# A change to a kernel

A Trainium2 kernel in Tile for eight cores. Each change is traced through the code before it is run; then its result is given, and at the end why.

## The inputs

From the reference program:

~~~python
kernel_name = 'mk_prb_d1_jaxref_r8_1e1753'
~~~

The reference program's inputs, by name, type and shape, before any split over the cores:

~~~text
L0_attn_X: bfloat16 [2, 2048, 128]
L0_attn_Wq: bfloat16 [4, 128, 128]
L0_attn_Wk: bfloat16 [4, 128, 128]
L0_attn_Wv: bfloat16 [4, 128, 128]
L0_attn_Wg: bfloat16 [4, 128, 128]
L0_attn_Wo: bfloat16 [4, 128, 128]
L0_attn_W1: bfloat16 [4, 128, 256]
L0_attn_W2: bfloat16 [4, 256, 128]
L0_attn_ln_scale: bfloat16 [128]
L0_attn_ln_bias: bfloat16 [128]
L0_attn_gn_scale: bfloat16 [4, 128]
L0_attn_gn_bias: bfloat16 [4, 128]
L0_ffn_wg: bfloat16 [128, 8]
L0_ffn_W1: bfloat16 [8, 128, 512]
L0_ffn_b1: bfloat16 [8, 512]
L0_ffn_W2: bfloat16 [8, 512, 128]
L0_ffn_b2: bfloat16 [8, 128]
~~~

## The kernel

This version passes the check below. Parts that the changes do not touch are left out, as marked.

~~~python
import numpy as np
import ml_dtypes
from concourse import mybir
import concourse.bass as bass
F32 = mybir.dt.float32
F16 = mybir.dt.float16
I32 = mybir.dt.int32
BF = mybir.dt.bfloat16
ALU = mybir.AluOpType
ACT = mybir.ActivationFunctionType
AX = mybir.AxisListType
L, D, F, H, DH = 4, 128, 256, 8, 16
E, FE = 8, 512
EPS = 1e-5
CAP = int(4096 / 8 * 1.25) + 1
SLOTS = 128
NB, U = 4, 2
NU = NB // U
MAGIC = float(0x5F3759DF)
def input_shard_spec():
    return {"L0_attn_X": ("core_a", ("core_b", "hbm"), None)}
def _tables():
# ... lines 23 to 29 left out
    for c in range(8):
        pos = (np.arange(512) + 512 * (c % 4)).astype(f32)
        ang = (pos[:, None] * inv[None, :]).astype(f32)
        cs, sn = np.cos(ang), np.sin(ang)
        cc = np.repeat(cs, 2, axis=1)
        sg = np.stack([-sn, sn], axis=-1).reshape(512, DH)
        for i, (g, s) in enumerate(((gq, 1.0), (gk, -1.0))):
            tc_ = (g[:, :, None] * cc[:, None, :]).reshape(NB, 128, D)
            ts_ = (g[:, :, None] * s * sg[:, None, :]).reshape(NB, 128, D)
            rot[c, :, i, 0] = tc_.transpose(1, 0, 2)
# ... lines 40 to 47 left out
    for i in range(4):
        cb[:, 4, 32 * i:32 * i + 32] = pp[:, None] == 4 * qq[None, :] + i
    cf = np.zeros((8, 128, 80), f32)
    for c in range(8):
        for r in range(8):
            if r // 4 == c // 4 and r < c:
                cf[c, :, r] = (gam ** (512.0 * (c - r)))[hh]
            if r < c:
                cf[c, :, 8 + r] = 1.0
        cf[c, :, 16] = (hh % 2) == 0
        cf[c, :, 17] = (hh % 2) == 1
        cf[c, :, 18:26] = 8 - np.arange(8)
        cf[c, :, 26:34] = np.arange(128)[:, None] + 128 * np.arange(8)[None, :]
        cf[c, :, 34:42] = 128 * np.arange(8)
        cf[c, :, 48:80] = (hh % 2)[:, None] == (np.arange(32) // DH)[None, :]
    dwt = np.zeros((8, 128, 8, 128), f32)
    for c in range(8):
        for r in range(8):
            dwt[c, :, r] = np.diag(cf[c, :, r])
    sel = np.zeros((8, 8, 128), f32)
    for e in range(8):
        sel[e, e] = 1.0
    bf = ml_dtypes.bfloat16
    return rot.astype(bf), cb.astype(bf), cf, sel.astype(bf), dwt.astype(bf)
def kernel(tc, ins, outs):
    nc = tc.nc
# ... lines 74 to 80 left out
    I = {k[3:]: v for k, v in ins.items()}
    V, A, P, T, S = nc.vector, nc.scalar, nc.gpsimd, nc.tensor, nc.sync
    grp = [list(range(8))]
    with tc.sbuf_pool(name="const", bufs=1) as cp, tc.sbuf_pool(name="work", bufs=2) as wp, \
            tc.psum_pool(name="px", bufs=1) as px:
        def mm(o, lhsT, rhs, start, stop=True):
            return T.matmul(o, lhsT=lhsT, rhs=rhs, start=start, stop=stop, skip_group_check=True)
        x = cp.tile([128, NB, D], BF, name="x")
        S.dma_start(out=x[:], in_=I["attn_X"][0].rearrange("(j p) d -> p j d", p=128))
        cb = cp.tile([128, 5, 128], BF, name="cb")
        vecb = cp.tile([128, 2 + 2 * L], BF, name="vecb")
        wqkv = cp.tile([128, L, 384], BF, name="wqkv")
        wg = cp.tile([128, L, D], BF, name="wg")
        wo = cp.tile([128, L, D], BF, name="wo")
        w1 = cp.tile([128, L, F], BF, name="w1")
        w2 = cp.tile([128, L, 2, D], BF, name="w2")
        rot = cp.tile([128, 2, 2, NB, 128], BF, name="rot")
        cf = cp.tile([128, 80], F32, name="cf")
        wgm = cp.tile([128, E], BF, name="wgm")
        sel_t = cp.tile([128, E, 128], BF, name="sel")
        b1_t = cp.tile([128, FE], BF, name="b1r")
        b2_t = cp.tile([128, D], BF, name="b2r")
# ... lines 103 to 106 left out
        w1m = cp.tile([128, E, FE], BF, name="w1m")
        w2m = cp.tile([128, E, 4, D], BF, name="w2m")
        pid = S.partition_id()
        def ld(eng, dst, src):
            eng.dma_start(out=dst, in_=src)
        def ld_l(eng, dst, name, ls):
            eng.dma_start(out=dst, in_=I["attn_" + name][ls].rearrange("l d f -> d l f"))
        dw = cp.tile([128, 8, 128], BF, name="dw")
# ... lines 115 to 142 left out
        def late_loads():
            for g in range(2):
                es = slice(4 * g, 4 * g + 4)
                ld(S, w1m[:, es], I["ffn_W1"][es].rearrange("e d f -> d e f"))
            for g in range(2):
                es = slice(4 * g, 4 * g + 4)
                ld(S, w2m[:, es], I["ffn_W2"][es].rearrange("e (c p) d -> p e c d", c=4))
        ident, tri, bdm, ones, perm = (cb[:, i] for i in range(5))
        wtab, prior, par, keyc, pcol, e128 = (cf[:, a:b] for a, b in ((0, 8), (8, 16), (16, 18), (18, 26), (26, 34), (34, 42)))
        par32 = cf[:, 48:80]
        LAT = {"PE": 190, "ACT": 170, "DVE": 150, "POOL": 90, "NET": 0, "IN": 0}
        FULL = 0.64
        SELF = {"PE": 0, "ACT": 170, "DVE": 115, "POOL": 90, "NET": 0, "IN": 0}
        class Plan:
            def __init__(self):
                self.ops, self.wr, self.rd, self.alts = [], {}, {}, {}
            def op(self, eng, cost, fn, r=(), w=(), at=None, tail=0, alt=()):
                i = len(self.ops)
                deps = set()
                for t in r:
                    deps.add(self.wr[t])
                for t in w:
                    if t in self.wr:
                        deps.add(self.wr[t])
                    deps.update(self.rd.get(t, ()))
                for t in r:
                    self.rd.setdefault(t, []).append(i)
                for t in w:
                    self.wr[t] = i
                    self.rd[t] = []
                banks = [t for t in (*r, *w) if t == "m" or t[0] in ("w", "bb", "X")]
                self.ops.append([eng, cost, fn, deps - {i}, at, tail, banks])
                if alt:
                    self.alts[i] = [(eng, cost, fn), *alt]
# ... lines 177 to 290 left out
            def emit(self):
                for i in self.order():
                    if self.ops[i][2] is not None:
                        self.ops[i][2]()
        plan = Plan()
        tiles = {}
        def tl(key, shape, dt, bufs=2):
            if key not in tiles:
                nm = "_".join(str(q) for q in (key[0],) + tuple(key[2:]))
                tiles[key] = wp.tile(shape, dt, name=nm, tag=nm, bufs=bufs)
            return tiles[key]
        def op(eng, cost, fn, r=(), w=(), at=None, tail=0, alt=()):
            plan.op(eng, cost, fn, r, w, at, tail, alt)
        def copy_op(n, dst, src, r, w, eng="ACT"):
            ways = [("ACT", act(n), lambda: A.activation(dst(), src, ACT.Copy)), ("DVE", vps(n), lambda: V.tensor_copy(dst(), src))]
            if eng == "DVE":
                ways.reverse()
            op(*ways[0], r=r, w=w, alt=ways[1:])
        def act(n, ptr=0, sb=0):
            return 51 + 0.833 * n + 93 * ptr + 43 * sb
        def vps(n, ptr=0):
            return 68 + 1.04 * n + 60 * ptr
        def vbf(n):
            return 68 + 0.52 * n
        nhalf = cp.tile([128, NB], F32, name="nhalf")
        zz = cp.tile([128, 256], BF, name="zz")
        warm = cp.tile([128, 1], F32, name="warm")
        st = cp.tile([128, NB, 6], F32, name="st0")
        mv = cp.tile([128, NB, 2], F32, name="mv0")
        ve = cp.tile([128, NB], F32, name="ve0")
        r0 = cp.tile([128, NB], F32, name="r0")
        v01 = cp.tile([128, NB], F32, name="v01")
        r01 = cp.tile([128, NB], F32, name="r01")
        xh0 = cp.tile([128, NB, D], BF, name="xh0")
        vec = cp.tile([128, 2 + 2 * L], F32, name="vec")
        lns, lnb = vec[:, 0:1], vec[:, 1:2]
        iota_i = cp.tile([128, E * SLOTS], I32, name="iota_i")
        iota = cp.tile([128, E * SLOTS], F16, name="iota")
        wv = wqkv[:, :, 256:384].rearrange("p l (h v) -> p l h v", h=H)
        vm = cp.tile([128, L, H], F32, name="vm")
        wos = cp.tile([128, L, 2, D], BF, name="wos")
        wsum = cp.tile([128, L, 2], F32, name="wsum")
        wrow = cp.tile([128, L, 4], BF, name="wrow")
        w2s = cp.tile([128, L, 2], F32, name="w2s")
        wot = cp.tile([128, L, 2, D], F32, name="wot")
        xn = cp.tile([128, NB, D], BF, name="xn")
        base = cp.tile([128, NB, D], F32, name="base")
        mean = [cp.tile([128, U], F32, name=f"mean{u}") for u in range(NU)]
        xt = [px.tile([128, U, D], F32, name=f"xres{u}") for u in range(NU)]
        xres = [t[:] for t in xt]
        bb = [px.tile([128, 512], F32, name=f"bb{u}") for u in range(NU)]
        wb = [px.tile([128, 512], F32, name=f"wb{i}") for i in range(3)]
        mb = px.tile([128, 512], F32, name="mb")
        wn = [0]
        W = U * 128
        G = U * H
        def bank():
            wn[0] += 1
            i = wn[0] % 3
            return wb[i], ("w", i)
        for t, at in (("x", 2900), ("cb", 4000), ("ln", 4500), ("Wk", 4900), ("Wv0", 4500), ("Wq", 5200), ("rotk", 6000), ("rotq", 6800), ("cf", 7100),
                      ("Wg", 7400), ("Wo", 7600), ("gn", 8300), ("dw", 9000), ("W1", 9300), ("W2", 9700), ("wgm", 9800), ("WL", 14500), ("bs", 15500), ("WM", 30000)):
# ... lines 353 to 360 left out
            op("POOL", 976, lambda: P.tensor_copy(iota[:], iota_i[:]), r=["iota_i"], w=["iota"])
# ... lines 362 to 366 left out
            op("DVE", 71, lambda: V.tensor_scalar(v01[:], mv[:, :, 1], 1.0 + EPS, EPS * EPS, ALU.mult, ALU.add), r=mvs, w=["v01"])
            for u in range(NU):
                js = slice(U * u, U * u + U)
                op("POOL", 664, lambda js=js: P.tensor_tensor(r01[:, js], v01[:, js], nhalf[:, js], ALU.pow), r=["v01", "nhalf"], w=[("r01", u)])
            op("DVE", 71, lambda: V.tensor_scalar(ve[:], mv[:, :, 1], EPS, None, ALU.add), r=mvs, w=["ve"])
            op("POOL", 983, lambda: P.tensor_tensor(r0[:], ve[:], nhalf[:], ALU.pow), r=["ve", "nhalf"], w=["r0"])
            op("DVE", 70, lambda: V.tensor_copy(vec[:, 0:2], vecb[:, 0:2]), r=["ln"], w=["lnv"])
            op("DVE", 71, lambda: V.tensor_scalar(vec[:, 2:2 + L], vecb[:, 2:2 + L], 0.5 * 0.375, None, ALU.mult), r=["gn"], w=["gnv0"])
            op("DVE", 71, lambda: V.tensor_scalar(vec[:, 2 + L:], vecb[:, 2 + L:], 0.5, None, ALU.mult), r=["gn"], w=["gnv1"])
            for j in range(NB):
                op("DVE", 223, lambda j=j: V.tensor_scalar(xh0[:, j], x[:, j], mv[:, j, 0:1], r01[:, j:j + 1], ALU.subtract, ALU.mult),
                   r=[("r01", j // U), ("mv", j)], w=[("xh0", j)])
            for j in range(NB):
                op("DVE", 323, lambda j=j: V.tensor_scalar(xres[j // U][:, j % U], x[:, j], mv[:, j, 0:1], r0[:, j:j + 1], ALU.subtract, ALU.mult),
                   r=["r0"], w=[("X", j // U)])
            for u in range(NU):
                copy_op(256, lambda u=u: xn[:, U * u:U * u + U], xres[u], [("X", u)], [("xn", u)])
        def prep_v(l):
            wvt = "Wv0" if l == 0 else "WL"
            op("DVE", 202, lambda: V.tensor_reduce(vm[:, l], wv[:, l], axis=AX.X, op=ALU.add), r=[wvt], w=[("vm", l)])
            e, n, c = ("DVE", V, 202) if l == 0 else ("POOL", P, 400)
            op(e, 73 if l == 0 else 180, lambda: n.tensor_scalar(vm[:, l], vm[:, l], 1.0 / DH, None, ALU.mult), r=[("vm", l)], w=[("vm", l)])
            op(e, c, lambda: n.tensor_tensor(wv[:, l], wv[:, l], vm[:, l].unsqueeze(2).to_broadcast([128, H, DH]), ALU.subtract), r=[("vm", l), wvt], w=[("wv", l)])
        def prep_o(l):
            wt, w2t = ("Wo", "W2") if l == 0 else ("WL", "WL")
            for k in range(2):
                op("ACT", 390, lambda k=k: A.activation(wot[:, l, k], wo[:, l], ACT.Copy, scale=vec[:, 2 + k * L + l:3 + k * L + l], accum_out=wsum[:, l, k:k + 1]),
                   r=[wt, f"gnv{k}"], w=[("wot", l, k)])
            e, n = ("DVE", V) if l == 0 else ("POOL", P)
            big, small = (335, 70) if l == 0 else (800, 180)
            ts = [("wot", l, 0), ("wot", l, 1)]
            op(e, small, lambda: n.tensor_scalar(wsum[:, l], wsum[:, l], 1.0 / D, None, ALU.mult), r=ts, w=[("wsum", l)])
            op(e, big, lambda: n.tensor_tensor(wos[:, l], wot[:, l], wsum[:, l].unsqueeze(2).to_broadcast([128, 2, D]), ALU.subtract), r=ts + [("wsum", l)], w=[("wos", l)])
            op(e, small, lambda: n.tensor_copy(wrow[:, l, 0:2], wsum[:, l]), r=[("wsum", l)], w=[("wrow", l)])
            if l < L - 1:
                for k in range(2):
                    def f(k=k):
                        wj = wp.tile([128, D], BF, name="wj")
                        A.activation(wj[:], w2[:, l, k], ACT.Copy, accum_out=w2s[:, l, k:k + 1])
                    op("ACT", 293, f, r=[w2t], w=[("w2s", l, k)])
                ts2 = [("w2s", l, 0), ("w2s", l, 1)]
                op(e, small, lambda: n.tensor_scalar(w2s[:, l], w2s[:, l], 1.0 / D, None, ALU.mult), r=ts2, w=[("w2m", l)])
                op(e, big, lambda: n.tensor_tensor(w2[:, l], w2[:, l], w2s[:, l].unsqueeze(2).to_broadcast([128, 2, D]), ALU.subtract), r=[("w2m", l)], w=[("w2c", l)])
                op(e, small, lambda: n.tensor_copy(wrow[:, l, 2:4], w2s[:, l]), r=[("w2m", l), ("wrow", l)], w=[("wrow2", l)])
        def rms(l, u, n):
            X, key = xres[u], (l, u, n)
            ss = ("ss",) + key
            op("DVE", 198, lambda: V.bn_stats(tl(("s6", l, n, u), [128, 6], F32)[:], X[:, 0]), r=[("X", u)], w=[("s6",) + key])
            op("ACT", 251, lambda: A.activation(tl(("sj", l, n, u), [128, D], BF)[:], X[:, 1], ACT.Square, scale=float(D) ** -0.5,
                                                accum_out=tl(("ss", l, n, u), [128, U, 2], F32)[:, 1, 1:2]), r=[("X", u)], w=[ss + (1,)])
            op("DVE", 75, lambda: V.bn_aggr(tl(("ss", l, n, u), [128, U, 2], F32)[:, 0], tiles["s6", l, n, u][:]), r=[("s6",) + key], w=[ss + (0,)])
            op("DVE", 70, lambda: V.tensor_scalar(tl(("v1", l, n, u), [128, U], F32)[:], tiles["ss", l, n, u][:, :, 1], EPS, None, ALU.add), r=[ss + (0,), ss + (1,)], w=[("v1",) + key])
            op("POOL", 664, lambda: P.tensor_tensor(tl(("rr", l, n, u), [128, U], F32)[:], tiles["v1", l, n, u][:], nhalf[:, 0:U], ALU.pow), r=[("v1",) + key], w=[("rr",) + key])
            def xa():
                for i in range(U):
                    A.activation(tl(("xh", l, n, u), [128, U, D], BF)[:, i], X[:, i], ACT.Copy, scale=tiles["rr", l, n, u][:, i:i + 1])
            op("DVE", 335, lambda: V.tensor_tensor(tl(("xh", l, n, u), [128, U, D], BF)[:], X, tiles["rr", l, n, u][:].unsqueeze(2).to_broadcast([128, U, D]), ALU.mult),
               r=[("X", u), ("rr",) + key], w=[("xh",) + key], alt=[("ACT", 502, xa)])
        def transposed(l, u, n, src, rt, tp, tok):
            key = (l, u, n)
            def f():
                tb, xh = tp.bitcast(BF), src()
                for i in range(U):
                    T.transpose(tb[:, 128 * i:128 * i + 128], xh[:, i], ident)
            op("PE", 214, f, r=rt + ["cb"], w=[tok])
            def lt():
                return tl(("lnT", l, n, u), [128, W], BF)[:], tp.bitcast(BF)[:, 0:W]
            def ga():
                t, p = lt()
                A.activation(t, p, ACT.Identity, bias=lnb, scale=lns)
            def gd():
                t, p = lt()
                V.tensor_scalar(t, p, lns, lnb, ALU.mult, ALU.add)
            ways = [("ACT", 451, ga), ("DVE", 319, gd)]
            if u == 1:
                ways.reverse()
            op(*ways[0], r=[tok, "lnv", "table"], w=[("lnT",) + key], alt=ways[1:])
        def rotate(pool, i, l, u, dep):
            js = slice(U * u, U * u + U)
            def fa(n):
                n.tensor_tensor(tl(("ra", l, i, u), [128, U, 128], BF)[:], tiles["qkv", l, u][:, :, 128 * i:128 * i + 128], rot[:, i, 0, js], ALU.mult)
            def fb(n):
                src = tiles["qkv", l, u][:, :, 128 * i:128 * i + 128].rearrange("p j (a s) -> p j a s", s=2)[:, :, :, ::-1]
                n.tensor_tensor(tl(("rb", l, i, u), [128, U, 128], BF)[:].rearrange("p j (a s) -> p (j a) s", s=2), src,
                                rot[:, i, 1, js].rearrange("p j (a s) -> p (j a) s", s=2), ALU.mult)
            after = [("sent", l)] if i == 0 else []
            for nm, f in (("ra", fa), ("rb", fb)):
                ways = [("DVE", 202, lambda f=f: f(V)), ("POOL", 625, lambda f=f: f(P))]
                if pool:
                    ways.reverse()
                op(*ways[0], r=[dep, "rotk" if i == 1 else "rotq"] + after, w=[(nm, i, l, u)], alt=ways[1:] if i == 0 else ())
        def qkv_t(l, u):
            return tl(("qkv", l, u), [128, U, 384], BF)
        def rr_(l, i, u):
            return tiles["ra", l, i, u], tiles["rb", l, i, u]
        def layer_a(l):
            tqs, wvt = [], ("wv", l)
            wk, wq, wgt = ("Wk", "Wq", "Wg") if l == 0 else ("WL",) * 3
            for u in range(NU):
                if l:
                    rms(l, u, 0)
                tqs.append(bank())
            for u in range(NU):
                tq, tok = tqs[u]
                if l == 0:
# ... lines 472 to 476 left out
                def fkv(u=u, kv=kv):
                    for i in range(U):
                        mm(kv[:, i], tiles["lnT", l, 0, u][:, 128 * i:128 * i + 128], wqkv[:, l, 128:384], True)
                op("PE", 430, fkv, r=[("lnT", l, u, 0), wk, wvt], w=[("bb", u)])
                copy_op(256, lambda u=u: qkv_t(l, u)[:, :, 128:256], kv[:, :, 0:128], [("bb", u)], [("k", l, u)])
                rotate(False, 1, l, u, ("k", l, u))
                copy_op(256, lambda u=u: qkv_t(l, u)[:, :, 256:384], kv[:, :, 128:256], [("bb", u)], [("v", l, u)])
                def fq(u=u, tq=tq):
                    for i in range(U):
                        mm(tq[:, 128 * i:128 * i + 128], tiles["lnT", l, 0, u][:, 128 * i:128 * i + 128], wqkv[:, l, 0:128], True)
                op("PE", 214, fq, r=[("lnT", l, u, 0), wq], w=[tok])
                copy_op(256, lambda u=u: qkv_t(l, u)[:, :, 0:128], tq[:, 0:W].rearrange("p (j f) -> p j f", j=U), [tok], [("q", l, u)])
            sp, spt = bank()
            for u in range(NU):
                def fs(u=u):
                    for g in range(4):
                        rows = slice(32 * g, 32 * g + 32)
                        for i in range(U):
                            for a in range(2):
                                mm(sp[rows, 384:416], rr_(l, 1, u)[a][:, i, rows], qkv_t(l, u)[:, i, 256 + 32 * g:288 + 32 * g],
                                   u == 0 and i == 0 and a == 0, u == NU - 1 and i == U - 1 and a == 1)
                op("PE", 150, fs, r=[("ra", 1, l, u), ("rb", 1, l, u), ("v", l, u)], w=[spt])
            op("DVE", 102, lambda: V.tensor_tensor(tl(("se", l), [128, 32], BF)[:], sp[:, 384:416], par32, ALU.mult), r=[spt, "cf"], w=[("se", l)])
            op("POOL", 100, lambda: send(l, 0, exch[l][2][:], tiles["se", l][:], True), r=[("se", l), ("open", l)] + (["cnt_sent"] if l == 1 else []), w=[("sent", l)])
            op("NET", 2300, None, r=[("sent", l)], w=[("ev", l)])
            for u in range(NU):
                rotate(u == 0, 0, l, u, ("q", l, u))
            for b in range(NB - 1):
                def fp(b=b):
                    for g in range(4):
                        rows = slice(32 * g, 32 * g + 32)
                        for i in range(b + 1):
                            for a in range(2):
                                mm(sp[rows, 32 * b:32 * b + 32], rr_(l, 1, i // U)[a][:, i % U, rows], qkv_t(l, i // U)[:, i % U, 256 + 32 * g:288 + 32 * g],
                                   b == 0 and i == 0 and a == 0, i == b and a == 1)
                op("PE", 110 + 30 * b, fp, r=[t for u in range(NU) for t in (("ra", 1, l, u), ("rb", 1, l, u), ("v", l, u))], w=[spt])
            op("DVE", 469, lambda: V.tensor_tensor(tl(("sm", l), [128, NB - 1, 128], BF)[:].rearrange("p b (g f) -> p b g f", g=4),
                                                   sp[:, 0:96].rearrange("p (b f) -> p b f", b=NB - 1).unsqueeze(2).to_broadcast([128, NB - 1, 4, 32]),
                                                   bdm.rearrange("p (g f) -> p g f", g=4).unsqueeze(1).to_broadcast([128, NB - 1, 4, 32]), ALU.mult), r=[spt], w=[("sm", l)])
            for u in (1, 0):
                def ft(i_, c, u=u):
                    for i in range(U):
                        for a in range(2):
                            mm(bb[u][:, c + 128 * i:c + 128 * i + 128], rr_(l, i_, u)[a][:, i], ident, a == 0, a == 1)
                op("PE", 430, lambda ft=ft: ft(1, W), r=[("ra", 1, l, u), ("rb", 1, l, u)], w=[("bb", u)])
                for e in range(2):
                    def ka(u=u, e=e):
                        A.activation(tl(("kT", l, u), [128, 2, W], BF)[:, e], bb[u][:, W:2 * W], ACT.Copy, scale=par[:, e:e + 1])
                    def kd(u=u, e=e):
                        V.tensor_scalar(tl(("kT", l, u), [128, 2, W], BF)[:, e], bb[u][:, W:2 * W], par[:, e:e + 1], None, ALU.mult)
                    ways = [("ACT", 358, ka), ("DVE", 392, kd)]
                    if e == 1:
                        ways.reverse()
                    op(*ways[0], r=[("bb", u), "cf"], w=[(f"kT{e}", l, u)], alt=ways[1:])
                op("PE", 430, lambda ft=ft: ft(0, 0), r=[("ra", 0, l, u), ("rb", 0, l, u)], w=[("bb", u)])
                copy_op(256, lambda u=u: tl(("qT", l, u), [128, W], BF)[:], bb[u][:, 0:W], [("bb", u)], [("qT", l, u)])
            for u in (1, 0):
                for g in range(4):
                    at, tok = (bb[u], ("bb", u)) if g == 0 else bank()
                    rows = slice(32 * g, 32 * g + 32)
                    def fa(u=u, at=at, rows=rows):
                        kT, qT = tiles["kT", l, u], tiles["qT", l, u]
                        for i in range(U):
                            for e in range(2):
                                c = 256 * i + 128 * e
                                mm(at[:, c:c + 128], kT[rows, e, 128 * i:128 * i + 128], qT[rows, 128 * i:128 * i + 128], True)
                    op("PE", 115, fa, r=[("kT0", l, u), ("kT1", l, u), ("qT", l, u)], w=[tok], tail=300)
                    av = at[:].rearrange("p (a n) -> p a n", n=128)
                    am = ("am", l, g, u)
                    if (g + u) % 2 == 0:
                        op("DVE", 602, lambda am=am, av=av: V.tensor_tensor(tl(am, [128, 2 * U, 128], BF)[:], av, tri.unsqueeze(1).to_broadcast([128, 2 * U, 128]), ALU.mult), r=[tok], w=[am])
                    else:
                        ar = ("ar", l, g, u)
                        op("ACT", 478, lambda ar=ar, av=av: A.activation(tl(ar, [128, 2 * U, 128], BF)[:], av, ACT.Copy), r=[tok], w=[ar])
                        op("POOL", 579, lambda am=am, ar=ar: P.affine_select(tl(am, [128, 2 * U, 128], BF)[:], tiles[ar][:], pattern=[[0, 2 * U], [1, 128]],
                                                                            compare_op=ALU.is_ge, fill=0.0, base=0, channel_multiplier=-1), r=[ar], w=[am])
            for u in (1, 0):
                def fav(u=u, g0=0, g1=2):
                    y = bb[u]
                    for i in range(U):
                        j = U * u + i
                        if g0 == 0:
                            if j:
                                mm(y[:, 128 * i:128 * i + 128], tiles["qT", l, u][:, 128 * i:128 * i + 128], tiles["sm", l][:, j - 1], i == 0, False)
                            else:
                                mm(y[:, 0:16], tiles["am", l, 0, 0][:, 0], qkv_t(l, 0)[:, 0, 256:272], True, False)
                    for g in range(g0, g1):
                        for i in range(U):
                            for e in range(2):
                                h = 2 * g + e
                                if u == 0 and i == 0 and h == 0:
                                    continue
                                mm(y[:, 128 * i + 16 * h:128 * i + 16 * h + 16], tiles["am", l, g, u][:, 2 * i + e], qkv_t(l, u)[:, i, 256 + 16 * h:272 + 16 * h], False, False)
                op("PE", 430, lambda fav=fav: fav(), r=[("am", l, g, u) for g in range(2)] + [("sm", l), ("qT", l, u), ("v", l, u)], w=[("bb", u)])
                op("PE", 220, lambda fav=fav: fav(g0=2, g1=4), r=[("am", l, g, u) for g in range(2, 4)] + [("v", l, u)], w=[("bb", u)])
            for u in range(NU):
                gp, tok = bank()
                op("PE", 213, lambda u=u, gp=gp: mm(gp[:, 0:W], wg[:, l], tiles["lnT", l, 0, u][:], True), r=[("lnT", l, u, 0), wgt], w=[tok])
                op("ACT", 264, lambda u=u, gp=gp: A.activation(tl(("th", l, u), [128, W], BF)[:], gp[:, 0:W], ACT.Tanh, scale=0.5), r=[tok, "table"], w=[("th", l, u)])
                op("DVE", 335, lambda u=u, gp=gp: V.scalar_tensor_tensor(tl(("gT", l, u), [128, W], BF)[:], tiles["th", l, u][:], 1.0, gp[:, 0:W], ALU.add, ALU.mult),
                   r=[tok, ("th", l, u)], w=[("gT", l, u)])
        def layer_b(l):
            w1t = "W1" if l == 0 else "WL"
            s0p, tok = bank()
            def f0():
                for r in range(8):
                    mm(s0p[:, 0:32], dw[:, r], exch[l][2][:, r], r == 0, r == 7)
            op("PE", 230, f0, r=[("ev", l), "dw"], w=[tok])
            op("DVE", 202, lambda: V.tensor_tensor(tl(("s0", l), [128, 128], BF)[:].rearrange("p (g f) -> p g f", g=4), s0p[:, 0:32].unsqueeze(1).to_broadcast([128, 4, 32]),
                                                   bdm.rearrange("p (g f) -> p g f", g=4), ALU.mult), r=[tok], w=[("s0", l)])
            if l < L - 1:
                op("POOL", 60, lambda: open_exchange(l + 1), r=[("ev", l), ("sent", l)], w=[("open", l + 1)])
            for u in range(NU):
                y, X, bt, xt_ = bb[u], xres[u], ("bb", u), ("X", u)
                k = (l, u)
                def fy(u=u, y=y):
                    for i in range(U):
                        sl = slice(128 * i, 128 * i + 128)
                        mm(y[:, sl], tiles["qT", l, u][:, sl], tiles["s0", l][:], False)
                op("PE", 214, fy, r=[("s0", l), ("qT", l, u)], w=[bt])
                op("ACT", 264, lambda u=u, y=y: A.activation(tl(("sq", l, u), [128, W], F32)[:], y[:, 0:W], ACT.Square), r=[bt], w=[("sq",) + k])
                def tn(nm, u=u):
                    return tl((nm, l, u), [128, G], F32)
                op("DVE", 335, lambda u=u, tn=tn: V.tensor_reduce(tn("gv")[:], tiles["sq", l, u][:].rearrange("p (a v) -> p a v", v=DH), axis=AX.X, op=ALU.add), r=[("sq",) + k], w=[("gv",) + k])
                op("DVE", 77, lambda tn=tn: V.tensor_scalar(tn("gv")[:], tn("gv")[:], 1.0 / DH, EPS, ALU.mult, ALU.add), r=[("gv",) + k], w=[("gv",) + k])
                op("DVE", 77, lambda tn=tn: V.tensor_scalar(tn("gy")[:].bitcast(I32), tn("gv")[:].bitcast(I32), -0.5, MAGIC, ALU.mult, ALU.add), r=[("gv",) + k], w=[("gy",) + k])
                op("DVE", 85, lambda tn=tn: V.tensor_tensor(tn("gt")[:], tn("gy")[:], tn("gy")[:], ALU.mult), r=[("gy",) + k], w=[("gt",) + k])
                op("DVE", 85, lambda tn=tn: V.tensor_tensor(tn("gt")[:], tn("gt")[:], tn("gv")[:], ALU.mult), r=[("gt",) + k], w=[("gt",) + k])
                op("DVE", 85, lambda tn=tn: V.scalar_tensor_tensor(tn("gt")[:], tn("gt")[:], -10.0 / 3.0, tn("gt")[:], ALU.add, ALU.mult), r=[("gt",) + k], w=[("gt",) + k])
                op("DVE", 85, lambda tn=tn: V.scalar_tensor_tensor(tn("gy")[:], tn("gt")[:], 5.0, tn("gy")[:], ALU.add, ALU.mult), r=[("gt",) + k], w=[("gy",) + k])
                op("DVE", 335, lambda u=u, y=y, tn=tn: V.tensor_tensor(tl(("yn", l, u), [128, W], BF)[:].rearrange("p (a v) -> p a v", v=DH),
                                                                      y[:, 0:W].rearrange("p (a v) -> p a v", v=DH), tn("gy")[:].unsqueeze(2).to_broadcast([128, G, DH]), ALU.mult),
                   r=[bt, ("gy",) + k], w=[("yn",) + k])
                ytp = y[:, 256:384].bitcast(BF)
                def fx(u=u, ytp=ytp):
                    for i in range(U):
                        T.transpose(ytp[:, 128 * i:128 * i + 128], tiles["yn", l, u][:, 128 * i:128 * i + 128], ident)
                op("PE", 214, fx, r=[("yn",) + k], w=[bt])
                def fo(nm, c, u=u, X=X):
                    for i in range(U):
                        mm(X[:, i], tiles[nm, l, u][:, 128 * i:128 * i + 128], wos[:, l, c], False, c == 0)
                op("PE", 214, lambda fo=fo: fo("gT", 1), r=[("gT",) + k, ("wos", l)], w=[xt_])
                op("DVE", 202, lambda u=u, ytp=ytp: V.tensor_tensor(tl(("yg", l, u), [128, W], BF)[:], ytp[:, 0:W], tiles["gT", l, u][:], ALU.mult), r=[bt, ("gT",) + k], w=[("yg",) + k])
                op("PE", 214, lambda fo=fo: fo("yg", 0), r=[("yg",) + k, ("wos", l)], w=[xt_])
                if l == L - 1:
                    op("PE", 120, lambda u=u: mean_mm(l, u), r=[("yg",) + k, ("gT",) + k, ("wrow", l)], w=["m"])
                    op("DVE", 71, lambda u=u: V.tensor_tensor(mean[u][:], mean[u][:], mb[:, 0:U], ALU.add), r=["m", ("mean", u)], w=[("mean", u)])
                    js = slice(U * u, U * u + U)
                    op("DVE", 335, lambda u=u, js=js: V.tensor_tensor(base[:, js], base[:, js], mean[u][:].unsqueeze(2).to_broadcast([128, U, D]), ALU.add),
                       r=[("mean", u), "base"], w=[("base", u)])
            for u in range(NU):
                rms(l, u, 1)
            for u in range(NU):
                y, X, bt, xt_ = bb[u], xres[u], ("bb", u), ("X", u)
                k = (l, u)
                transposed(l, u, 1, (lambda u=u: tiles["xh", l, 1, u]), [("xh", l, u, 1)], y[:, 384:512], bt)
                hb, ht = bank()
                for c, hp, tok in ((0, y, bt), (1, hb, ht)):
                    op("PE", 213, lambda u=u, c=c, hp=hp: mm(hp[:, 0:W], w1[:, l, 128 * c:128 * c + 128], tiles["lnT", l, 1, u][:], True), r=[("lnT", l, u, 1), w1t], w=[tok])
                for c, hp, tok in ((0, y, bt), (1, hb, ht)):
                    first = l == 2 and u == 0 and c == 0
                    op("ACT", 264 + (1283 if first else 0), lambda u=u, c=c, hp=hp: A.activation(tl(("hT", l, u), [128, 2, W], BF)[:, c], hp[:, 0:W], ACT.Gelu_apprx_tanh),
                       r=[tok, "gelu" if l == 2 else "table"], w=[("hT", c) + k])
                def f2(c, u=u, X=X):
                    for i in range(U):
                        mm(X[:, i], tiles["hT", l, u][:, c, 128 * i:128 * i + 128], w2[:, l, c], False, c == 1)
                for c in range(2):
                    op("PE", 213, lambda f2=f2, c=c: f2(c), r=[("hT", c) + k] + ([("w2c", l)] if l < L - 1 else ["WL"]), w=[xt_])
                if l < L - 1:
                    op("PE", 220, lambda u=u: mean_mm(l, u), r=[("yg",) + k, ("gT",) + k, ("hT", 0) + k, ("hT", 1) + k, ("wrow", l), ("wrow2", l)], w=["m"])
                    if l == 0:
                        op("DVE", 70, lambda u=u: V.tensor_copy(mean[u][:], mb[:, 0:U]), r=["m"], w=[("mean", u)])
                    else:
                        op("DVE", 71, lambda u=u: V.tensor_tensor(mean[u][:], mean[u][:], mb[:, 0:U], ALU.add), r=["m", ("mean", u)], w=[("mean", u)])
        def mean_mm(l, u):
            gT, yg = tiles["gT", l, u], tiles["yg", l, u]
            for i in range(U):
                sl = slice(128 * i, 128 * i + 128)
                mm(mb[:, i:i + 1], gT[:, sl], wrow[:, l, 1:2], i == 0, False)
                mm(mb[:, i:i + 1], yg[:, sl], wrow[:, l, 0:1], False, False)
                if l < L - 1:
                    for c in range(2):
                        mm(mb[:, i:i + 1], tiles["hT", l, u][:, c, sl], wrow[:, l, 2 + c:3 + c], False, c == 1)
        cnt = cp.tile([128, E], F32, name="cnt")
        cnts = cp.tile([128, 8, E], F32, name="cnts")
        gate = cp.tile([128, NB], F32, name="gate")
        oh = cp.tile([128, NB, E], BF, name="oh")
        ok = cp.tile([128, NB], F32, name="ok")
        ovi = cp.tile([128, 1], I32, name="ovi")
        ovm = cp.tile([128, 1], F32, name="ovm")
        slot = cp.tile([128, NB], F32, name="slot")
        hi = cp.tile([128, NB], BF, name="hi")
        lo = cp.tile([128, NB], BF, name="lo")
        rk = cp.tile([128, NB], F32, name="rk")
        cw = cp.tile([128, NB], F32, name="cw")
        sb = cp.tile([128, NB], F32, name="sb")
        mx = cp.tile([128, NB], F32, name="mx")
        mk_ = cp.tile([128, NB], F32, name="mk_")
        sme = cp.tile([128, NB], F32, name="sme")
        off = cp.tile([128, E], F32, name="off")
        cs = cp.tile([128, E], F32, name="cs")
        big = {n: cp.tile([128, NB, E], F32, name=n) for n in ("lgs", "tz", "key", "den", "cums", "se1", "se2")}
        lgs, tz, key, den, cums, se1, se2 = (big[n] for n in ("lgs", "tz", "key", "den", "cums", "se1", "se2"))
        xT = cp.tile([128, 512], BF, name="xT")
        srow = cp.tile([128, 512], F16, name="srow")
        pm = cp.tile([128, NB, E * SLOTS], BF, name="pm")
        xg = cp.tile([128, E * SLOTS], BF, name="xg")
        pt = cp.tile([128, E, 512], BF, name="pt")
        ys = cp.tile([128, E, D], BF, name="ys")
        hsg = cp.tile([128, E, 512], BF, name="hsg")
        def bc(a):
            return a[:].unsqueeze(2).to_broadcast([128, NB, E])
        def bj(a):
            return a.unsqueeze(1).to_broadcast([128, NB, E])
        def moe_route():
            def v(cost, r, w, fn):
                op("DVE", cost, fn, r=r, w=w)
            def p(cost, r, w, fn):
                op("POOL", cost, fn, r=r, w=w)
            def ftr():
                for j in range(NB):
                    T.transpose(mb[:].bitcast(BF)[:, 128 * j:128 * j + 128], x[:, j], ident)
            op("PE", 430, ftr, r=["x", "cb"], w=["m"])
            copy_op(512, lambda: xT[:], mb[:].bitcast(BF)[:, 0:512], ["m"], ["xT"])
            def flg():
                for j in range(NB):
                    mm(mb[:, 8 * j:8 * j + 8], xT[:, 128 * j:128 * j + 128], wgm[:], j == 0)
                mm(mb[:, 32:40], ones, wgm[:], False)
# ... lines 705 to 717 left out
            def fcum():
                for j in range(NB):
                    mm(mb[:, 8 * j:8 * j + 8], tri, oh[:, j], j == 0, j == 0)
                    for i in range(j):
                        mm(mb[:, 8 * j:8 * j + 8], ones, oh[:, i], False, i == j - 1)
                for i in range(NB):
                    mm(mb[:, 32:40], ones, oh[:, i], False, i == 3)
# ... lines 725 to 743 left out
            v(73, ["sl", "ok"], ["sl"], lambda: V.scalar_tensor_tensor(slot[:], slot[:], 1.0, ok[:], ALU.add, ALU.mult))
            v(71, ["sl"], ["slot"], lambda: V.tensor_scalar(slot[:], slot[:], -1.0, None, ALU.add))
# ... lines 746 to 748 left out
                op("DVE", 396, lambda j=j: V.tensor_scalar(pm[:, j], iota[:], slot[:, j:j + 1], None, ALU.is_equal), r=["slot", "iota"], w=[("pm", j)])
# ... lines 750 to 753 left out
            def fsr():
                for j in range(NB):
                    sl = slice(128 * j, 128 * j + 128)
                    mm(mb[:, sl], hi[:, j:j + 1].to_broadcast([128, 128]), ident, j == 0, False)
                    mm(mb[:, sl], lo[:, j:j + 1].to_broadcast([128, 128]), ident, False)
# ... lines 759 to 761 left out
                op("DVE", 263, lambda e=e: V.tensor_scalar(pt[:, e], srow[:], pcol[:, e:e + 1], None, ALU.is_equal), r=["srow", "cf"], w=[("pt", e)])
        def moe_experts():
            for e in range(E):
                def fb(e=e):
                    for c in range(4):
                        mm(mb[:, 128 * c:128 * c + 128], b1_t[:, 128 * c:128 * c + 128], sel_t[:, e], c == 0, False)
                op("PE", 430, fb, r=["bs"], w=["m"])
                def fh(e=e):
                    for c in range(4):
                        mm(mb[:, 128 * c:128 * c + 128], w1m[:, e, 128 * c:128 * c + 128], xg[:, 128 * e:128 * e + 128], False)
                op("PE", 430, fh, r=["WM", "held", ("xg", e // 4)], w=["m"])
                op("ACT", 478 + (1283 if e == 0 else 0), lambda e=e: A.activation(hsg[:, e], mb[:], ACT.Gelu), r=["m"] + [("hT", c, 1, u) for c in range(2) for u in range(2)], w=[("hs", e)])
            op("POOL", 550, lambda: P.tensor_copy(base[:], x[:]), r=["x", "held"], w=["base"])
        def moe_over():
            mo, tok = bank()
            op("PE", 300, lambda: overflow(mo), r=[("hs", e) for e in range(E)] + ["gate", "ovi", "ok", "oh", "bs", "WM"], w=["gelu", "m", tok, "base"])
        def moe_combine():
            for q in range(4):
                for e in (2 * q, 2 * q + 1):
                    def fy(e=e):
                        yq = mb[:, 128 * (e % 2):128 * (e % 2) + 128]
                        mm(yq, sel_t[:, e], b2_t[:], e % 2 == 0, False)
                        for c in range(4):
                            mm(yq, hsg[:, e, 128 * c:128 * c + 128], w2m[:, e, c], False, c == 3)
                    op("PE", 535, fy, r=[("hs", e), "WM", "bs"], w=["m"])
                copy_op(256, lambda q=q: ys[:, 2 * q:2 * q + 2].rearrange("p e d -> p (e d)"), mb[:, 0:256], ["m"], [("ys", q)])
            for j in range(NB):
                for h in range(2):
                    def fm(j=j, h=h):
                        for e in range(4 * h, 4 * h + 4):
                            mm(mb[:, 128 * j:128 * j + 128], pt[:, e, 128 * j:128 * j + 128], ys[:, e], j == 0 and e == 0, e == 7)
                    op("PE", 430, fm, r=[("pt", e) for e in range(E)] + [("ys", q) for q in range(4)], w=["m"])
            for j in range(NB):
                op("DVE", 263, lambda j=j: V.scalar_tensor_tensor(base[:, j], mb[:, 128 * j:128 * j + 128], gate[:, j:j + 1], base[:, j], ALU.mult, ALU.add), r=["m", "gate"], w=["base"])
        def moe_gate():
            def v(cost, r, w, fn):
                op("DVE", cost, fn, r=r, w=w)
            v(135, ["cnts", "cf"], ["cna"], lambda: V.tensor_tensor(cnts[:], cnts[:], prior.unsqueeze(2).to_broadcast([128, 8, E]), ALU.mult))
            v(135, ["cna"], ["off"], lambda: V.tensor_reduce(off[:], cnts[:].rearrange("p r e -> p e r"), axis=AX.X, op=ALU.add))
            v(102, ["off", "oh"], ["se2"], lambda: V.tensor_tensor(se2[:], oh[:], bj(off[:]), ALU.mult))
            v(102, ["se2"], ["ga"], lambda: V.tensor_reduce(gate[:], se2[:], axis=AX.X, op=ALU.add))
            v(73, ["ga", "rk"], ["gb"], lambda: V.tensor_tensor(gate[:], gate[:], rk[:], ALU.add))
            v(73, ["gb", "cw"], ["gate"], lambda: V.scalar_tensor_tensor(gate[:], gate[:], float(CAP), cw[:], ALU.is_lt, ALU.mult))
        def overflow(mo):
            ovr = nc.values_load(ovi[0:1, 0:1], min_val=0, max_val=512)
            with tc.If(ovr > SLOTS):
                mbf = mb[:].bitcast(BF)
                ohv = wp.tile([128, NB, E], BF, name="ohv", bufs=1)
                nok = wp.tile([128, NB], F32, name="nok", bufs=1)
                V.tensor_scalar(nok[:], ok[:], -1.0, 1.0, ALU.mult, ALU.add)
                V.tensor_tensor(ohv[:], oh[:], nok[:].unsqueeze(2).to_broadcast([128, NB, E]), ALU.mult)
                for j in range(NB):
                    T.transpose(mbf[:, 128 * j:128 * j + 128], xn[:, j], ident)
                    T.transpose(mbf[0:8, 512 + 128 * j:640 + 128 * j], ohv[:, j], ident)
                xnT = wp.tile([128, 512], BF, name="xnT", bufs=1)
                V.tensor_copy(xnT[:], mbf[:, 0:512])
                ohT = wp.tile([8, 512], BF, name="ohT", bufs=1)
                V.tensor_copy(ohT[:], mbf[0:8, 512:1024])
                for e in range(E):
                    mm(mb[:], sel[:, e], ohT[:], True)
                    xm = wp.tile([128, 512], BF, name="xm", bufs=1)
                    V.tensor_tensor(xm[:], xnT[:], mb[:], ALU.mult)
                    b1e = wp.tile([8, FE], BF, name="b1e", bufs=1)
                    V.tensor_scalar(b1e[:], b1r[:], sel[:, e, 0:1], None, ALU.mult)
                    for c in range(4):
                        mm(mb[:], b1e[:, 128 * c:128 * c + 128], ohT[:], True, False)
                        mm(mb[:], w1m[:, e, 128 * c:128 * c + 128], xm[:], False)
                        hs = wp.tile([128, 512], BF, name="hs", bufs=2)
                        A.activation(hs[:], mb[:], ACT.Gelu)
                        mm(mo[:], w2m[:, e, c], hs[:], e == 0 and c == 0, False)
                mm(mo[:], b2r, ohT[:], False)
                mos = wp.tile([128, 512], BF, name="mos", bufs=1)
                V.tensor_copy(mos[:], mo[:])
                for j in range(NB):
                    T.transpose(mbf[:, 128 * j:128 * j + 128], mos[:, 128 * j:128 * j + 128], ident)
                for j in range(NB):
                    V.scalar_tensor_tensor(base[:, j], mbf[:, 128 * j:128 * j + 128], gate[:, j:j + 1], base[:, j], ALU.mult, ALU.add)
        exch = {}
        def open_exchange(l):
            ev = cp.tile([128, 8, 32], BF, name=f"ev{l}")
            cm = tc.collective(replica_groups=grp, shared_outs=[ev[:]] + ([cnts[:]] if l == 1 else []), sems=2 if l == 1 else 1)
            exch[l] = (cm, cm.__enter__(), ev)
        def send(l, i, dst, src, last):
            cc = exch[l][1]
            inc = cc.remote_dma_broadcast_einops(dst, src, remote_sem=cc.sems[i], repeat="R p f -> S p R f")
            cc.wait_inc(cc.sems[i], inc, acquire=[dst])
            if last:
                exch[l][0].__exit__(None, None, None)
        ET = mybir.EngineType
        with tc.manual_schedule(engines={ET.PE, ET.Activation, ET.DVE, ET.Pool}):
            startup()
            op("POOL", 60, lambda: open_exchange(0), w=[("open", 0)], at=5000)
            prep_v(0)
            prep_o(0)
            layer_a(0)
            def hold():
                P.memset(w1m[:, :, 0:1], 0.0)
                P.memset(w2m[:, :, 0, 0:1], 0.0)
                late_loads()
            op("POOL", 120, hold, r=[("sent", 0)], w=["held"])
            layer_b(0)
            prep_v(1)
            prep_o(1)
            moe_route()
            layer_a(1)
            layer_b(1)
            prep_v(2)
            prep_o(2)
            moe_gate()
            moe_gather()
            moe_experts()
            layer_a(2)
            moe_over()
            layer_b(2)
            prep_v(3)
            prep_o(3)
            moe_combine()
            layer_a(3)
            layer_b(3)
            allf = cp.tile([128, 8, 512], BF, name="allf")
            fo = cp.tile([128, 512], BF, name="fo")
            ov = out[:, :, :].flatten().rearrange("(r p f) -> p r f", r=8, p=128)
            for u in range(NU):
                op("DVE", 335, lambda u=u: V.tensor_tensor(tl(("fin", 0, u), [128, U, D], BF)[:], xres[u], base[:, U * u:U * u + U], ALU.add), r=[("X", u), ("base", u)], w=[("fin", u)])
                pb, tok = bank()
                def fp(u=u, pb=pb):
                    for i in range(U):
                        rows = slice(32 * (U * u + i), 32 * (U * u + i) + 32)
                        for q in range(4):
                            mm(pb[rows, 128 * q:128 * q + 128], perm[:, 32 * q:32 * q + 32], tiles["fin", 0, u][:, i], True)
                op("PE", 430, fp, r=[("fin", u)], w=[tok])
                ps = slice(64 * u, 64 * u + 64)
                for q in range(2):
                    copy_op(256, lambda ps=ps, q=q: fo[ps, 256 * q:256 * q + 256], pb[ps, 256 * q:256 * q + 256], [tok], [("fo", u, q)], ("ACT", "DVE")[q])
            plan.emit()
            cm = tc.collective(replica_groups=grp, shared_outs=[allf[:]], sems=1)
            cc = cm.__enter__()
            inc = cc.remote_dma_broadcast_einops(allf[:], fo[:], remote_sem=cc.sems[0], repeat="R p f -> S p R f")
            cc.wait_inc(cc.sems[0], inc, acquire=[allf[:]])
            cm.__exit__(None, None, None)
            S.dma_start(out=ov[:, 0:4], in_=allf[:, 0:4])
            S.dma_start(out=ov[:, 4:8], in_=allf[:, 4:8])
~~~

## The check

Each version is built for the chip and then run in the instruction-level simulator with its race detector on. The run must end, and the outputs must be finite and agree with the reference within bounds. A version can fail by a data race, a semaphore race, a deadlock, NaN or inf, wrong values, a read of memory that it has not written, or a refusal by the build. The simulator fills memory that was never written with NaN and refuses most reads of bytes that still belong to an earlier tile. Tile gives a tile its slot at its first write; tiles of one tag take their slots in the order in which the code first writes them, while other ready work may be reordered; a deadlock over slots is found when the kernel is built.

## Change 1, to the kernel above

~~~diff
--- before.py
+++ after.py
@@ -455,6 +455,10 @@
                 if pool:
                     ways.reverse()
                 op(*ways[0], r=[dep, "rotk" if i == 1 else "rotq"] + after, w=[(nm, i, l, u)], alt=ways[1:] if i == 0 else ())
+        def from_state(y, l, u, i, state, start):
+            for g in range(4):
+                rows = slice(32 * g, 32 * g + 32)
+                mm(y[:, 128 * i + 32 * g:128 * i + 32 * g + 32], tiles["qT", l, u][rows, 128 * i:128 * i + 128], state[rows], start and g == 0, False)
         def qkv_t(l, u):
             return tl(("qkv", l, u), [128, U, 384], BF)
         def rr_(l, i, u):
@@ -501,6 +505,12 @@
             op("NET", 2300, None, r=[("sent", l)], w=[("ev", l)])
             for u in range(NU):
                 rotate(u == 0, 0, l, u, ("q", l, u))
+            for u in range(NU):
+                gp, tok = bank()
+                op("PE", 213, lambda u=u, gp=gp: mm(gp[:, 0:W], wg[:, l], tiles["lnT", l, 0, u][:], True), r=[("lnT", l, u, 0), wgt], w=[tok])
+                op("ACT", 264, lambda u=u, gp=gp: A.activation(tl(("th", l, u), [128, W], BF)[:], gp[:, 0:W], ACT.Tanh, scale=0.5), r=[tok, "table"], w=[("th", l, u)])
+                op("DVE", 335, lambda u=u, gp=gp: V.scalar_tensor_tensor(tl(("gT", l, u), [128, W], BF)[:], tiles["th", l, u][:], 1.0, gp[:, 0:W], ALU.add, ALU.mult),
+                   r=[tok, ("th", l, u)], w=[("gT", l, u)])
             for b in range(NB - 1):
                 def fp(b=b):
                     for g in range(4):
@@ -510,9 +520,8 @@
                                 mm(sp[rows, 32 * b:32 * b + 32], rr_(l, 1, i // U)[a][:, i % U, rows], qkv_t(l, i // U)[:, i % U, 256 + 32 * g:288 + 32 * g],
                                    b == 0 and i == 0 and a == 0, i == b and a == 1)
                 op("PE", 110 + 30 * b, fp, r=[t for u in range(NU) for t in (("ra", 1, l, u), ("rb", 1, l, u), ("v", l, u))], w=[spt])
-            op("DVE", 469, lambda: V.tensor_tensor(tl(("sm", l), [128, NB - 1, 128], BF)[:].rearrange("p b (g f) -> p b g f", g=4),
-                                                   sp[:, 0:96].rearrange("p (b f) -> p b f", b=NB - 1).unsqueeze(2).to_broadcast([128, NB - 1, 4, 32]),
-                                                   bdm.rearrange("p (g f) -> p g f", g=4).unsqueeze(1).to_broadcast([128, NB - 1, 4, 32]), ALU.mult), r=[spt], w=[("sm", l)])
+            op("DVE", 170, lambda: V.tensor_tensor(tl(("sm", l), [128, NB - 1, 32], BF)[:], sp[:, 0:96].rearrange("p (b f) -> p b f", b=NB - 1),
+                                                   par32.unsqueeze(1).to_broadcast([128, NB - 1, 32]), ALU.mult), r=[spt, "cf"], w=[("sm", l)])
             for u in (1, 0):
                 def ft(i_, c, u=u):
                     for i in range(U):
@@ -557,7 +566,7 @@
                         j = U * u + i
                         if g0 == 0:
                             if j:
-                                mm(y[:, 128 * i:128 * i + 128], tiles["qT", l, u][:, 128 * i:128 * i + 128], tiles["sm", l][:, j - 1], i == 0, False)
+                                from_state(y, l, u, i, tiles["sm", l][:, j - 1], i == 0)
                             else:
                                 mm(y[:, 0:16], tiles["am", l, 0, 0][:, 0], qkv_t(l, 0)[:, 0, 256:272], True, False)
                     for g in range(g0, g1):
@@ -569,12 +578,6 @@
                                 mm(y[:, 128 * i + 16 * h:128 * i + 16 * h + 16], tiles["am", l, g, u][:, 2 * i + e], qkv_t(l, u)[:, i, 256 + 16 * h:272 + 16 * h], False, False)
                 op("PE", 430, lambda fav=fav: fav(), r=[("am", l, g, u) for g in range(2)] + [("sm", l), ("qT", l, u), ("v", l, u)], w=[("bb", u)])
                 op("PE", 220, lambda fav=fav: fav(g0=2, g1=4), r=[("am", l, g, u) for g in range(2, 4)] + [("v", l, u)], w=[("bb", u)])
-            for u in range(NU):
-                gp, tok = bank()
-                op("PE", 213, lambda u=u, gp=gp: mm(gp[:, 0:W], wg[:, l], tiles["lnT", l, 0, u][:], True), r=[("lnT", l, u, 0), wgt], w=[tok])
-                op("ACT", 264, lambda u=u, gp=gp: A.activation(tl(("th", l, u), [128, W], BF)[:], gp[:, 0:W], ACT.Tanh, scale=0.5), r=[tok, "table"], w=[("th", l, u)])
-                op("DVE", 335, lambda u=u, gp=gp: V.scalar_tensor_tensor(tl(("gT", l, u), [128, W], BF)[:], tiles["th", l, u][:], 1.0, gp[:, 0:W], ALU.add, ALU.mult),
-                   r=[tok, ("th", l, u)], w=[("gT", l, u)])
         def layer_b(l):
             w1t = "W1" if l == 0 else "WL"
             s0p, tok = bank()
@@ -582,8 +585,7 @@
                 for r in range(8):
                     mm(s0p[:, 0:32], dw[:, r], exch[l][2][:, r], r == 0, r == 7)
             op("PE", 230, f0, r=[("ev", l), "dw"], w=[tok])
-            op("DVE", 202, lambda: V.tensor_tensor(tl(("s0", l), [128, 128], BF)[:].rearrange("p (g f) -> p g f", g=4), s0p[:, 0:32].unsqueeze(1).to_broadcast([128, 4, 32]),
-                                                   bdm.rearrange("p (g f) -> p g f", g=4), ALU.mult), r=[tok], w=[("s0", l)])
+            op("DVE", 102, lambda: V.tensor_copy(tl(("s0", l), [128, 32], BF)[:], s0p[:, 0:32]), r=[tok], w=[("s0", l)], alt=[("ACT", 80, lambda: A.activation(tl(("s0", l), [128, 32], BF)[:], s0p[:, 0:32], ACT.Copy))])
             if l < L - 1:
                 op("POOL", 60, lambda: open_exchange(l + 1), r=[("ev", l), ("sent", l)], w=[("open", l + 1)])
             for u in range(NU):
@@ -591,8 +593,7 @@
                 k = (l, u)
                 def fy(u=u, y=y):
                     for i in range(U):
-                        sl = slice(128 * i, 128 * i + 128)
-                        mm(y[:, sl], tiles["qT", l, u][:, sl], tiles["s0", l][:], False)
+                        from_state(y, l, u, i, tiles["s0", l], False)
                 op("PE", 214, fy, r=[("s0", l), ("qT", l, u)], w=[bt])
                 op("ACT", 264, lambda u=u, y=y: A.activation(tl(("sq", l, u), [128, W], F32)[:], y[:, 0:W], ACT.Square), r=[bt], w=[("sq",) + k])
                 def tn(nm, u=u):
~~~

### Trace

1. The hunks, in order.
   - `from_state` is new: four matmuls, g = 0..3, `lhsT` = `qT[rows, 128 cols]`, `rhs` = `state[rows]`, output `y[:, 128*i+32*g : +32]`.
   - The gate block (`gp`, `th`, `gT`) moves from the end of `layer_a` to just after the `rotate` of queries. It touches two `bank()` calls and tags `th_u`, `gT_u`.
   - `sm` shrinks to [128, 3, 32], masked with `par32`, and adds a read of `cf`.
   - `fav` calls `from_state` with `sm` and `start = (i == 0)`.
   - The old gate block is removed.
   - `s0` becomes [128, 32], a plain copy, with an ACT alternative.
   - `fy` calls `from_state` with `s0`, start False.

2. Does the narrower state hold the same numbers? Row p of `sp[:, 0:96]` carries, in 32 columns, two heads of group p // 32. `par32` is `(hh % 2) == (arange(32) // DH)`, so it keeps the 16 columns of the row's own head. Before, `bdm` spread this to 128 columns with zeros outside the block. Now group g's rows feed only columns 32g..32g+31, where the remaining rows contributed zero. The sums are equal.

3. `s0` has no mask any more. What arrives in `exch[l][2]` is `se`, already multiplied by `par32` before `send`, and `dw[:, r]` is `np.diag(...)`, which scales rows without mixing them. So `s0p[:, 0:32]` is masked already. That suspicion closes on the `se` line.

4. Shapes and operand legality of the new elementwise operations. `sp[:, 0:96]` as [128, 3, 32] times a broadcast fp32 `par32`: one PSUM input, one SBUF input, bf16 to SBUF. The copy to `s0` on DVE or ACT reads PSUM and writes SBUF. Both engines may read PSUM. `cf` is loaded and named in the reads.

5. Slicing: `tiles["sm", l][:, j - 1]` is [128, 32], and `[rows]` gives [32, 32]. `tiles["s0", l][rows]` is the same. `qT[rows, 128*i:128*i+128]` is [32, 128]. K is 32 on both operands, with equal start partitions 0, 32, 64, 96, and the output is [128, 32]. The kernel's `fa` uses the same stationary and moving starts, so the operand form itself is accepted.

6. Bank rotation after the gate moves. Let `sp` be bank i. The two `gp` calls take i+1 and i+2. The next `bank()`, for u = 1, g = 1, is i again. Can attention overwrite `sp` too early? The `fp` operations write `spt` and `sm` reads it; the attention operation writes the same token later in program order, so `deps.update(self.rd.get(t, ()))` orders it. The number of `bank()` calls per layer is unchanged. This closes.

7. Gate inputs: `lnT` is read under `("lnT", l, u, 0)` and `wgt`, both created earlier. `gT_u` and `th_u` are created in layer order with two slots each, and the readers of layer l-2 come before layer l. No cycle shows in the printed lines; `order` is left out.

8. Start flags, with the matmuls taken one after another. For u = 1: i = 0, g = 0 has start True and clears the bits of all of `bb[1]`; g = 1, 2, 3 write clear columns 32..127 and overwrite; i = 1 writes 128..255 likewise. For u = 0: the `y[:, 0:16]` matmul starts the bank, then j = 1 uses `from_state` with start False over clear columns 128..255. `fy` later adds where bits are set. In strict sequence the accumulation is right.

9. Are those four matmuls in strict sequence in the array? g = 0 uses array rows 0..31, g = 1 rows 32..63, g = 2 rows 64..95, g = 3 rows 96..127. They are four different row tiles. All write partitions 0..127 of the one bank `y = bb[u]`, in columns 128i+32g. The Trainium skill's PSUM page states that different row tiles cannot access the same PSUM bank at the same time, that the ISA does not prevent it, and that two TensorE writes from different row tiles of one tiling mode into one bank × quadrant raise the collision error; at 4 or more fp32 columns it is error 1004. Here each matmul writes 32 columns, and disjoint columns do not help, since the collision is by bank and quadrant.

10. Does anything keep g and g+1 apart? The four calls sit in one plan operation (`fav` or `fy`), emitted back to back on PE with no other engine between them. The Trainium skill's TensorE page says matmuls on different row groups run concurrently, starting about 4 ns apart, each lasting its full span. Program-order start and finish does not remove that overlap. Dependencies generated between two PE instructions are queue order only, which does not cover row tiles. No semaphore is written by hand.

11. Did the earlier code meet this condition? In `fa`, `at, tok = (bb[u], ("bb", u)) if g == 0 else bank()` gives each g its own bank: `bb[u]` for g = 0, and the three rotating banks for g = 1, 2, 3. Within one g the four matmuls share one row tile. The old state product was `qT[:, sl]` with K = 128, occupying all row groups, so successive ones could not overlap as separate row tiles. `fs` and `fp` use full K and write different column tiles, `sp[rows, ...]`, in different quadrants. So the old lines keep the 32-row tiles of one layer in separate banks, and the new helper is the first unconditional place that puts four into one.

12. Trips: layer 0, u = 1, `fav`: i = 0, g = 0..3 is the first clash in `bb[1]`, then i = 1. A middle trip is u = 0, where only i = 1 calls it. In `fy`, both u and both i repeat it. The last trip is layer 3, u = 1, i = 1. Between i = 0, g = 3 and i = 1, g = 0 the row tiles differ too.

13. Remaining places: `sm` and `s0` take fewer bytes than before, so space does not grow. `send`, `open_exchange` and the collective semaphores are untouched.

14. Weighing: values, shapes, rotation and tile lifetimes close. What remains is the unordered writes of four row tiles into one PSUM bank, met in layer 0 on any schedule, since the four matmuls are always consecutive. The forecast is a PSUM bank conflict reported as a race. The doubt is whether the simulator tracks overlap between row tiles on one queue; if it does not, the numbers come out right.

Verdict before the run: it fails with a data race (chance of passing: 30 in 100).

### Result

The version failed with a data race.

~~~text
concourse.bass_interp.WorkerRaceCondition: Worker process crashed during simulation: 1 (exit code 1), 3 (exit code 1), 4 (exit code 1), 5 (exit code 1), 6 (exit code 1), 7 (exit code 1), 8 (exit code 1)
Worker 1 raised bass_rust.PsumBankConflict: PSUM bank conflict (core 0): PE WRITE(bb1_179) and the earlier PE WRITE(bb1_179) both use PSUM bank 3, partitions 0-31, and nothing orders them: the earlier instruction is PE instruction #364 and engine PE is only synchronized with PE instructions through #310. PSUM collision: two Tensor Engine matmuls from different row tiles (stationary operands at SBUF partitions 0 and 32, tiling mode 32x128) write the same PSUM bank quadrant (partitions 0-127 and 0-127) without ordering. The PE array runs different row tiles of one tiling mode concurrently; on tr [cut]
Prior Instruction I-525 :  PE Matmult wait:S[Activation_88]>=18 out=[dt.float32@bb1_179_set:[[512, 128], [1, 32]]] in=[dt.bfloat16@sm_436_set+32:[[96, 32], [1, 32]], dt.bfloat16@qT_1_438_set:[[256, 32], [1, 128]]] start_tensor_calc=True stop_tensor_calc=False tile_size=(32, 128) tile_position=(0, 0) ldweights=False  layer=timed_kernel
Current Instruction I-526 :  PE Matmult out=[dt.float32@bb1_179_set+32:[[512, 128], [1, 32]]] in=[dt.bfloat16@sm_436_set+3104:[[96, 32], [1, 32]], dt.bfloat16@qT_1_438_set+8192:[[256, 32], [1, 128]]] start_tensor_calc=False stop_tensor_calc=False tile_size=(32, 128) tile_position=(32, 0) ldweights=False  layer=timed_kernel
Prior Instruction Traceback:
File "kernel.py", line 897, in kernel
plan.emit()
File "kernel.py", line 294, in emit
self.ops[i][2]()
File "kernel.py", line 579, in <lambda>
op("PE", 430, lambda fav=fav: fav(), r=[("am", l, g, u) for g in range(2)] + [("sm", l), ("qT", l, u), ("v", l, u)], w=[("bb", u)])
~~~

## Why change 1 failed

Another version passed the same check. Against the failing version (the hunks that bear on the fault; 5 others are left out):

~~~diff
--- before.py
+++ after.py
@@ -455,10 +456,6 @@
                 if pool:
                     ways.reverse()
                 op(*ways[0], r=[dep, "rotk" if i == 1 else "rotq"] + after, w=[(nm, i, l, u)], alt=ways[1:] if i == 0 else ())
-        def from_state(y, l, u, i, state, start):
-            for g in range(4):
-                rows = slice(32 * g, 32 * g + 32)
-                mm(y[:, 128 * i + 32 * g:128 * i + 32 * g + 32], tiles["qT", l, u][rows, 128 * i:128 * i + 128], state[rows], start and g == 0, False)
         def qkv_t(l, u):
             return tl(("qkv", l, u), [128, U, 384], BF)
         def rr_(l, i, u):
@@ -520,8 +517,9 @@
                                 mm(sp[rows, 32 * b:32 * b + 32], rr_(l, 1, i // U)[a][:, i % U, rows], qkv_t(l, i // U)[:, i % U, 256 + 32 * g:288 + 32 * g],
                                    b == 0 and i == 0 and a == 0, i == b and a == 1)
                 op("PE", 110 + 30 * b, fp, r=[t for u in range(NU) for t in (("ra", 1, l, u), ("rb", 1, l, u), ("v", l, u))], w=[spt])
-            op("DVE", 170, lambda: V.tensor_tensor(tl(("sm", l), [128, NB - 1, 32], BF)[:], sp[:, 0:96].rearrange("p (b f) -> p b f", b=NB - 1),
-                                                   par32.unsqueeze(1).to_broadcast([128, NB - 1, 32]), ALU.mult), r=[spt, "cf"], w=[("sm", l)])
+            op("DVE", 469, lambda: V.tensor_tensor(tl(("sm", l), [128, NB - 1, 128], BF)[:].rearrange("p b (g f) -> p b g f", g=4),
+                                                   sp[:, 0:96].rearrange("p (b f) -> p b f", b=NB - 1).unsqueeze(2).to_broadcast([128, NB - 1, 4, 32]),
+                                                   bdm.rearrange("p (g f) -> p g f", g=4).unsqueeze(1).to_broadcast([128, NB - 1, 4, 32]), ALU.mult), r=[spt], w=[("sm", l)])
             for u in (1, 0):
                 def ft(i_, c, u=u):
                     for i in range(U):
@@ -566,7 +564,7 @@
                         j = U * u + i
                         if g0 == 0:
                             if j:
-                                from_state(y, l, u, i, tiles["sm", l][:, j - 1], i == 0)
+                                mm(y[:, 128 * i:128 * i + 128], tiles["qT", l, u][:, 128 * i:128 * i + 128], tiles["sm", l][:, j - 1], i == 0, False)
                             else:
                                 mm(y[:, 0:16], tiles["am", l, 0, 0][:, 0], qkv_t(l, 0)[:, 0, 256:272], True, False)
                     for g in range(g0, g1):
@@ -585,7 +583,8 @@
                 for r in range(8):
                     mm(s0p[:, 0:32], dw[:, r], exch[l][2][:, r], r == 0, r == 7)
             op("PE", 230, f0, r=[("ev", l), "dw"], w=[tok])
-            op("DVE", 102, lambda: V.tensor_copy(tl(("s0", l), [128, 32], BF)[:], s0p[:, 0:32]), r=[tok], w=[("s0", l)], alt=[("ACT", 80, lambda: A.activation(tl(("s0", l), [128, 32], BF)[:], s0p[:, 0:32], ACT.Copy))])
+            op("DVE", 202, lambda: V.tensor_tensor(tl(("s0", l), [128, 128], BF)[:].rearrange("p (g f) -> p g f", g=4), s0p[:, 0:32].unsqueeze(1).to_broadcast([128, 4, 32]),
+                                                   bdm.rearrange("p (g f) -> p g f", g=4), ALU.mult), r=[tok], w=[("s0", l)])
             if l < L - 1:
                 op("POOL", 60, lambda: open_exchange(l + 1), r=[("ev", l), ("sent", l)], w=[("open", l + 1)])
             for u in range(NU):
@@ -593,7 +592,8 @@
                 k = (l, u)
                 def fy(u=u, y=y):
                     for i in range(U):
-                        from_state(y, l, u, i, tiles["s0", l], False)
+                        sl = slice(128 * i, 128 * i + 128)
+                        mm(y[:, sl], tiles["qT", l, u][:, sl], tiles["s0", l][:], False)
                 op("PE", 214, fy, r=[("s0", l), ("qT", l, u)], w=[bt])
                 op("ACT", 264, lambda u=u, y=y: A.activation(tl(("sq", l, u), [128, W], F32)[:], y[:, 0:W], ACT.Square), r=[bt], w=[("sq",) + k])
                 def tn(nm, u=u):
~~~

`from_state` runs g = 0..3 back to back, with `rows = slice(32 * g, 32 * g + 32)` taken from both `qT` and `state`. Each matmul therefore uses K = 32 in a different row tile, yet all four write partitions 0–127 of one bank, `y = bb[u]`.

The message names the first pair, both in `bb1` (bank 3). I-525 has tile position (0, 0), `start_tensor_calc=True` and `sm` offset 32. I-526 has position (32, 0), output +32 and `sm` offset 3104 = 32·96 + 32. That is u = 1, i = 0, j = 2, g = 0 against g = 1. The layer is not printed; likely 0. The earlier matmul is #364 and PE is synchronized only through #310. Disjoint columns do not help.

The deciding rule is in the message and on the Trainium skill's PSUM page: TensorE writes from different row tiles of one tiling mode must not use one bank and quadrant at the same time, and software must order them.

The repair deletes `from_state` and restores the single K = 128 matmuls in `fav` and `fy`, with `sm` and `s0` widened to 128 masked columns by `bdm`. No partial row tile remains there, so this is a cure. A chip would be harmed: the page measured error 1004 at 4 or more fp32 columns, and each matmul here writes 32.

The trace in hindsight. Step 9 decided it, with step 10 showing that nothing separates g from g+1; step 12's first clash in `bb[1]` at i = 0 matches I-525 and I-526. Step 14's doubt, whether the simulator tracks row-tile overlap on one queue, is settled: it does. Step 2 leaned on the left-out definitions of `hh` and `bdm`, steps 3 and 4 on left-out loads of `dw` and `cf`, and step 7 on the left-out `order`. The run stopped at the conflict before any output was compared, so the values of the narrower states stay unchecked.

To carry over. When a K = 128 matmul is split into 32-row pieces to skip zero blocks, check that pieces starting at different SBUF partitions do not write the same PSUM bank and quadrant unordered; disjoint columns and TensorE queue order do not protect them.
